# A change to a kernel

A Trainium2 kernel in Tile for eight cores. Each change is traced through the code before it is run; then its result is given, and at the end why.

## The inputs

From the reference program:

~~~python
kernel_name = 'mk_recurrent_d1_jaxref_r8_3e0b0f'
~~~

The reference program's inputs, by name, type and shape, before any split over the cores:

~~~text
L0_attn_x: bfloat16 [8, 512, 128]
L0_attn_Wq: bfloat16 [128, 128]
L0_attn_Wk: bfloat16 [128, 128]
L0_attn_Wv: bfloat16 [128, 128]
L0_attn_Wo: bfloat16 [128, 128]
L0_attn_compressibility: bfloat16 [16, 1, 1]
L0_attn_phase_threshold: bfloat16 [16, 1, 1]
L0_ffn_norm1_w: bfloat16 [128]
L0_ffn_norm2_w: bfloat16 [128]
L0_ffn_wq: bfloat16 [128, 128]
L0_ffn_wk: bfloat16 [128, 128]
L0_ffn_wv: bfloat16 [128, 128]
L0_ffn_wo: bfloat16 [128, 128]
L0_ffn_router_w: bfloat16 [128, 8]
L0_ffn_sh_gate: bfloat16 [128, 256]
L0_ffn_sh_up: bfloat16 [128, 256]
L0_ffn_sh_down: bfloat16 [256, 128]
L0_ffn_e_gate: bfloat16 [8, 128, 256]
L0_ffn_e_up: bfloat16 [8, 128, 256]
L0_ffn_e_down: bfloat16 [8, 256, 128]
~~~

## The kernel

This version passes the check below.

~~~python
import numpy as np
import ml_dtypes
import concourse.bass as bass
import concourse.tile as tile
from concourse import mybir
F32 = mybir.dt.float32
BF = mybir.dt.bfloat16
F16 = mybir.dt.float16
AF = mybir.ActivationFunctionType
OP = mybir.AluOpType
AX = mybir.AxisListType
RSQ8 = 8.0**-0.5
SHIFT = -141.0
LIM_MAX = 127000.0
LIM_MEAN = 1100.0
def input_shard_spec():
    return {"L0_attn_x": (("core_a", "core_b", "hbm"), None, None)}
def _consts():
    p = np.arange(128)
    ident = np.eye(128, dtype=np.float32)
    causal = (p[:, None] <= p[None, :]).astype(np.float32)
    oneB = np.stack([(p % 4 == 3) & (p % 32 < 8), SHIFT * (p % 32 == 3)], axis=1).astype(np.float32)
    maskA = (((p[:, None] % 32) // 16 == np.arange(2)[None, :]) & (p[:, None] % 16 < 8)).astype(np.float32)
    oneA = (((p[:, None] % 32) // 16 == np.arange(2)[None, :]) & (p[:, None] % 16 == 8)).astype(np.float32)
    iota = np.tile(np.arange(8, dtype=np.float32)[None, :], (128, 1))
    selA = np.zeros((16, 2, 128), np.float32)
    for g in range(2):
        for pp in range(128):
            selA[4 * (pp // 32) + 2 * g + (pp % 32) // 16, g, pp] = 1.0
    rowA = np.stack([p % 16 < 8, p % 16 == 8] * 2, axis=1)
    f32 = np.concatenate([oneB, maskA, oneA, iota, rowA, ident], axis=1).astype(np.float32)
    selE = np.zeros((8, 8, 128), np.float32)
    for e in range(8):
        selE[e, e, :] = 1.0
    hsel = (4 * (p // 32) + p % 4)[:, None] == np.arange(16)[None, :]
    bf = np.concatenate([ident, causal, causal, hsel], axis=1)
    b16 = ml_dtypes.bfloat16
    return f32, selA.reshape(16, 256), bf.astype(b16), selE.reshape(8, 1024).astype(b16)
def kernel(tc, ins, outs):
    nc = tc.nc
    out = outs[0]
    cf_np, sA_np, cb_np, sE_np = _consts()
    cf_d = nc.inline_tensor(cf_np, name="consts_f")
    sA_d = nc.inline_tensor(sA_np, name="consts_sa")
    cb_d = nc.inline_tensor(cb_np, name="consts_b")
    sE_d = nc.inline_tensor(sE_np, name="consts_se")
    I = {k[3:]: v[tuple(slice(None) for _ in v.shape)] for k, v in ins.items()}
    with (
        tc.sbuf_pool(name="cst", bufs=1) as cst,
        tc.sbuf_pool(name="wrk", bufs=2) as wrk,
        tc.psum_pool(name="pss", bufs=3) as pss,
        tc.psum_pool(name="psa", bufs=1) as psa,
    ):
        def sb(name, shape, dt=F32):
            return cst.tile(list(shape), dt, name=name)
        def ps2(dt=F32):
            return pss.tile([128, 2, 512 if dt == F32 else 1024], dt, tag="s", name="s")
        def bankof(tag, shape=(128, 512), dt=F32):
            return psa.tile(list(shape), dt, tag=tag, name=tag)
        x = sb("x", [128, 4, 128], BF)
        nc.sync.dma_start(out=x[:], in_=I["attn_x"][0].rearrange("(p t) d -> p t d", t=4))
        cb = sb("cb", cb_np.shape, BF)
        nc.scalar.dma_start(out=cb[:], in_=cb_d[:, :])
        wA = sb("wA", [128, 4, 128], BF)
        small = sb("small", [128, 4], BF)
        nc.scalar.dma_start(out=small[0:16, 2:3], in_=I["attn_compressibility"].rearrange("h a b -> h (a b)"))
        nc.sync.dma_start(out=wA[:, 0, :], in_=I["attn_Wq"][:, :])
        nc.scalar.dma_start(out=small[0:16, 3:4], in_=I["attn_phase_threshold"].rearrange("h a b -> h (a b)"))
        nc.sync.dma_start(out=wA[:, 1, :], in_=I["attn_Wk"][:, :])
        nc.scalar.preload_act_table_set("natural_log_exp_and_others")
        selA = sb("selA", [16, 256])
        nc.sync.dma_start(out=selA[:], in_=sA_d[:, :])
        cf = sb("cf", cf_np.shape)
        nc.sync.dma_start(out=cf[:], in_=cf_d[:, :])
        wB = sb("wB", [128, 4, 128], BF)
        nc.gpsimd.dma_start(out=wA[:, 2, :], in_=I["attn_Wv"][:, :])
        nc.gpsimd.dma_start(out=wB[:, 0, :], in_=I["ffn_wq"][:, :])
        nc.sync.dma_start(out=wB[:, 1, :], in_=I["ffn_wk"][:, :])
        nc.sync.dma_start(out=small[:, 0:1], in_=I["ffn_norm1_w"].unsqueeze(1))
        nc.sync.dma_start(out=wB[:, 2, :], in_=I["ffn_wv"][:, :])
        nc.sync.dma_start(out=wA[:, 3, :], in_=I["attn_Wo"][:, :])
        nc.sync.dma_start(out=wB[:, 3, :], in_=I["ffn_wo"][:, :])
        nc.sync.dma_start(out=small[:, 1:2], in_=I["ffn_norm2_w"].unsqueeze(1))
        rw = sb("rw", [128, 8], BF)
        nc.sync.dma_start(out=rw[:], in_=I["ffn_router_w"][:, :])
        selE = sb("selE", [8, 1024], BF)
        nc.sync.dma_start(out=selE[:], in_=sE_d[:, :])
        gw = sb("gw", [128, 9, 256], BF)
        uw = sb("uw", [128, 9, 256], BF)
        dw = sb("dw", [128, 9, 2, 128], BF)
        nc.sync.dma_start(out=gw[:, 8, :], in_=I["ffn_sh_gate"][:, :])
        nc.sync.dma_start(out=uw[:, 8, :], in_=I["ffn_sh_up"][:, :])
        nc.sync.dma_start(out=dw[:, 8], in_=I["ffn_sh_down"].rearrange("(f p) d -> p f d", p=128))
        oneB, qshift, maskA, oneA, iota = cf[:, 0:1], cf[:, 1:2], cf[:, 2:4], cf[:, 4:6], cf[:, 6:14]
        rowA, identf = cf[:, 14:18], cf[:, 18:146]
        identb, causal, hsel = cb[:, 0:128], cb[:, 128:384], cb[:, 384:400]
        mhalf = sb("mhalf", [128, 2])
        nc.gpsimd.memset(mhalf[:], -0.5)
        wqA = sb("wqA", [128, 2, 128], BF)
        wkA = sb("wkA", [128, 2, 128], BF)
        nc.gpsimd.memset(wqA[:].bitcast(F32), 0.0)
        nc.gpsimd.memset(wkA[:].bitcast(F32), 0.0)
        qkB = sb("qkB", [128, 2, 4, 512], BF)
        wqk = sb("wqk", [128, 2, 4, 8, 4], BF)
        vA = sb("vA", [128, 16, 2, 96], BF)
        vB = sb("vB", [128, 16, 2, 96], F16)
        for v in (vA, vB):
            nc.gpsimd.memset(v[:, :, :, 16:48].bitcast(F32), 0.0)
            for mh in range(2):
                nc.gpsimd.memset(v[:, :, mh, :].rearrange("p a (m c) -> p a m c", c=48)[:, :, :, 8:16], 1.0)
        prologue = tc.manual_schedule()
        prologue.__enter__()
        st = sb("st", [128, 4, 6])
        mv = sb("mv", [128, 4, 2])
        for t in range(4):
            nc.vector.bn_stats(st[:, t, :], x[:, t, :])
        for t in range(4):
            nc.vector.bn_aggr(mv[:, t, :], st[:, t, :])
        vv = sb("vv", [128, 2, 4])
        nc.vector.tensor_scalar(vv[:, 0, :], mv[:, :, 1], 1e-5, None, op0=OP.add)
        nc.vector.tensor_scalar(vv[:, 1, :], mv[:, :, 1], 1.0 + 1e-6, 1e-11, op0=OP.mult, op1=OP.add)
        lv, rr, sv = sb("lv", [128, 2, 4]), sb("rr", [128, 2, 4]), sb("sv", [16, 8])
        nc.scalar.activation(lv[:], vv[:], AF.Ln)
        nc.scalar.activation(sv[:, 0:1], small[0:16, 2:3], AF.Abs)
        nc.scalar.activation(rr[:], lv[:], AF.Exp, scale=-0.5)
        nc.scalar.activation(sv[:, 1:2], sv[:, 0:1], AF.Exp, scale=-1.0)
        nc.scalar.activation(sv[:, 2:3], sv[:, 1:2], AF.Ln, bias=1.0)
        rA, rB = rr[:, 0, :], rr[:, 1, :]
        xn = sb("xn", [128, 4, 128], BF)
        hn = sb("hn", [128, 4, 128])
        xn32 = sb("xn32", [128, 4, 128])
        def xn_op(t):
            nc.vector.tensor_scalar(xn[:, t, :], x[:, t, :], mv[:, t, 0:1], rA[:, t : t + 1], op0=OP.subtract, op1=OP.mult)
        xn_op(0)
        xn_op(1)
        nc.vector.tensor_scalar(sv[:, 3:4], small[0:16, 2:3], 0.0, 1e-6, op0=OP.max, op1=OP.add)
        nc.vector.tensor_tensor(sv[:, 4:5], sv[:, 2:3], sv[:, 3:4], op=OP.add)
        xn_op(2)
        nc.vector.reciprocal(sv[:, 5:6], sv[:, 4:5])
        xn_op(3)
        nc.vector.tensor_scalar(sv[:, 6:7], sv[:, 5:6], RSQ8, None, op0=OP.mult)
        nc.vector.scalar_tensor_tensor(sv[:, 7:8], small[0:16, 3:4], -1.0, sv[:, 5:6], op0=OP.mult, op1=OP.mult)
        for t in range(4):
            nc.vector.tensor_scalar(hn[:, t, :], x[:, t, :], mv[:, t, 0:1], rB[:, t : t + 1], op0=OP.subtract, op1=OP.mult)
        ptw = ps2(BF)
        for n in range(2):
            nc.tensor.transpose(ptw[:, 0, 128 * n : 128 * n + 128], wA[:, n, :], identb)
        for n, dst in enumerate((wqA, wkA)):
            src = ptw[:, 0, 128 * n : 128 * n + 128].rearrange("p (i g c) -> p g i c", i=4, g=2)
            for g in range(2):
                d = dst[:, g, :].rearrange("p (c s) -> p c s", s=16)[:, :, 0:8]
                nc.scalar.activation(d, src[:, g].rearrange("p i (b d) -> p i b d", b=2), AF.Copy)
        pxt = ps2(BF)
        for t in range(4):
            nc.tensor.transpose(pxt[:, 0, 128 * t : 128 * t + 128], xn[:, t, :], identb)
        xT = sb("xT", [128, 512], BF)
        nc.scalar.activation(xT[:].rearrange("c (p t) -> c t p", t=4), pxt[:, 0, 0:512].rearrange("c (t p) -> c t p", t=4), AF.Copy)
        psc = ps2()
        for g in range(2):
            nc.tensor.matmul(psc[:, 0, 2 * g : 2 * g + 2], lhsT=selA[:, 128 * g : 128 * g + 128], rhs=sv[:, 6:8], start=True, stop=True)
        sbA = sb("sbA", [128, 4])
        nc.vector.tensor_tensor(sbA[:], psc[:, 0, 0:4], rowA, op=OP.mult)
        nc.scalar.preload_act_table_set("sigmoid_and_others")
        nrm = sb("nrm", [128, 2])
        nc.gpsimd.tensor_copy(nrm[:, 0:1], small[:, 0:1])
        for n in range(2):
            nc.gpsimd.tensor_copy(wqk[:, n], wB[:, n, :].rearrange("p (i m d) -> p i d m", i=4, m=4))
        nc.gpsimd.tensor_copy(qkB[:, 0].rearrange("p m q -> p (m q)"), qshift.broadcast_to([128, 2048]))
        nc.gpsimd.tensor_copy(qkB[:, 1].rearrange("p m q -> p (m q)"), oneB.broadcast_to([128, 2048]))
        prologue.__exit__(None, None, None)
        qA = sb("qA", [128, 2, 512], BF)
        kA = sb("kA", [128, 4, 512], BF)
        def projA_k(g, b, pk):
            nc.vector.tensor_scalar(kA[:, 2 * g + b, :], pk[:], maskA[:, b : b + 1], oneA[:, b : b + 1], op0=OP.mult, op1=OP.add)
        def projA_k(g, b, pk):
            nc.vector.tensor_scalar(kA[:, 2 * g + b, :], pk, maskA[:, b : b + 1], oneA[:, b : b + 1], op0=OP.mult, op1=OP.add)
        def projA(g):
            pq = bankof("accB")[:]
            pk = ps2()[:, 0, :] if g == 0 else bankof("accA")[:]
            nc.tensor.matmul(pq, lhsT=wqA[:, g, :], rhs=xT[:], start=True, stop=True)
            nc.tensor.matmul(pk, lhsT=wkA[:, g, :], rhs=xT[:], start=True, stop=True)
            nc.vector.tensor_scalar(qA[:, g, :], pq, sbA[:, 2 * g : 2 * g + 1], sbA[:, 2 * g + 1 : 2 * g + 2], op0=OP.mult, op1=OP.add)
            if g == 0:
                nc.scalar.activation(kA[:, 0, :], pk, AF.Identity, bias=oneA[:, 0:1], scale=maskA[:, 0:1])
                return pk
            projA_k(g, 0, pk)
            projA_k(g, 1, pk)
        wvo = sb("wvo", [128, 2, 128], BF)
        hT = sb("hT", [128, 512], BF)
        hL = sb("hL", [128, 512], BF)
        qk2 = sb("qk2", [128, 2, 2, 512], BF)
        def wv_prep(tag):
            ptv = bankof(tag, (128, 1024), BF)
            for n in range(2):
                nc.tensor.transpose(ptv[:, 128 * n : 128 * n + 128], wA[:, 2 + n, :], identb)
            nc.vector.tensor_copy(wvo[:].rearrange("p n c -> p (n c)"), ptv[:, 0:256])
        def h_prep(tag):
            pht = bankof(tag)
            for t in range(4):
                nc.tensor.transpose(pht[:, 128 * t : 128 * t + 128], hn[:, t, :], identf)
            nc.vector.tensor_scalar(hT[:], pht[:], nrm[:, 0:1], None, op0=OP.mult)
            nc.vector.scalar_tensor_tensor(hL[:], pht[:], nrm[:, 0:1], hT[:], op0=OP.mult, op1=OP.subtract)
        def vproj(dst, parts, w, tag):
            pv = bankof(tag)
            for t in range(4):
                for n, lhs in enumerate(parts):
                    nc.tensor.matmul(pv[:, 128 * t : 128 * t + 128], lhsT=lhs[:, 128 * t : 128 * t + 128], rhs=w, start=n == 0, stop=n == len(parts) - 1)
            src = pv[:].rearrange("p (a h m c) -> p a h m c", a=16, h=2, m=2)
            for mh in range(2):
                d = dst[:, :, mh, :].rearrange("p a (m c) -> p a m c", c=48)[:, :, :, 0:8]
                nc.vector.tensor_copy(d, src[:, :, mh])
        def projB(n, tag):
            pq = bankof(tag)
            w = wqk[:, n].rearrange("p i d m -> p (i d m)")
            nc.tensor.matmul(pq[:], lhsT=w, rhs=hT[:], start=True, stop=False)
            nc.tensor.matmul(pq[:], lhsT=w, rhs=hL[:], start=False, stop=True)
            if n == 0:
                nc.vector.tensor_copy(qk2[:, n, 0, :], pq[:])
            else:
                nc.vector.tensor_scalar(qk2[:, n, 0, :], pq[:], 1.0, 0.0, op0=OP.mult, op1=OP.add, accum_out=gd[:, 0:1])
            nc.gpsimd.tensor_tensor(sq[:, n, :], qk2[:, n, 0, :], qk2[:, n, 0, :], op=OP.mult)
            nc.vector.tensor_tensor(qk2[:, n, 1, :], pq[:], qk2[:, n, 0, :], op=OP.subtract)
            scr = tc.dram_tile([2, 128, 512], BF, name=f"scr{n}")
            nc.sync.dma_start(out=scr.rearrange("a p q -> p a q"), in_=qk2[:, n])
            scrs[n] = scr
        scrs = {}
        def spread():
            for n in range(2):
                for r, part in enumerate(((0, 0, 1), (0, 1, 0))[n]):
                    dst = qkB[:].rearrange("(j r) n m q -> j r n (m q)", r=4)[:, r, n]
                    nc.sync.dma_start(out=dst, in_=scrs[n][part].rearrange("(j m) q -> j (m q)", m=4))
        def expert_loads():
            for h in range(2):
                es = slice(4 * h, 4 * h + 4)
                nc.sync.dma_start(out=gw[:, es, :], in_=I["ffn_e_gate"][es].rearrange("e d f -> d e f"))
                nc.sync.dma_start(out=uw[:, es, :], in_=I["ffn_e_up"][es].rearrange("e d f -> d e f"))
                nc.sync.dma_start(
                    out=dw[:, es].rearrange("p e f d -> p (e f) d"),
                    in_=I["ffn_e_down"][es].rearrange("e (f p) d -> p (e f) d", p=128),
                )
        sq = sb("sq", [128, 2, 512], BF)
        gd = sb("gd", [128, 1])
        km = sb("km", [128, 1], BF)
        gh = sb("gh", [16, 8])
        flag = sb("flag", [1, 1], mybir.dt.int32)
        def guard_norms():
            nc.vector.scalar_tensor_tensor(km[:], gd[:], 512.0**-2, gd[:], op0=OP.mult, op1=OP.mult)
            for n, tag in enumerate(("accB", "accA")):
                pn = bankof(tag)
                nc.tensor.matmul(pn[0:16, :], lhsT=hsel, rhs=sq[:, n, :], start=True, stop=True)
                nc.vector.reduce_max(gh[:, n : n + 1], pn[0:16], axis=AX.X)
            pm = bankof("accB")
            nc.tensor.matmul(pm[0:16, 0:1], lhsT=hsel, rhs=km[:], start=True, stop=True)
            nc.vector.scalar_tensor_tensor(gh[:, 2:3], pm[0:16, 0:1], LIM_MAX / LIM_MEAN, gh[:, 1:2], op0=OP.mult, op1=OP.max)
            nc.vector.tensor_tensor(gh[:, 3:4], gh[:, 2:3], gh[:, 0:1], op=OP.mult)
            nc.vector.tensor_scalar(gh[:, 4:5], gh[:, 3:4], LIM_MAX, None, op0=OP.is_gt)
        def guard_flag():
            pf = bankof("accB")
            nc.tensor.matmul(pf[0:1, 0:1], lhsT=gh[:, 4:5], rhs=gh[:, 4:5], start=True, stop=True)
            nc.vector.tensor_copy(flag[:], pf[0:1, 0:1])
        def guard():
            eng = (mybir.EngineType.PE, mybir.EngineType.DVE, mybir.EngineType.SP)
            bad = nc.values_load(flag[0:1, 0:1], engines=eng, min_val=0, max_val=16)
            with tc.If(bad > 0):
                Mx = sb("Mx", [128, 4, 4, 4])
                for m in range(4):
                    for qt in range(4):
                        for p in range(2):
                            ps = ps2()
                            for j in range(2):
                                r = slice(32 * (2 * p + j), 32 * (2 * p + j) + 32)
                                nc.tensor.matmul(ps[:, j, :], lhsT=qkB[r, 0, m, 128 * qt : 128 * qt + 128], rhs=qkB[r, 1, m, :], start=True, stop=True)
                            nc.vector.reduce_max(Mx[:, qt, m, 2 * p : 2 * p + 2], ps[:], axis=AX.X)
                Mb = sb("Mb", [128, 2, 4, 16], BF)
                mv_ = Mx[:].rearrange("p t m i -> p t (m i)")
                nc.vector.tensor_scalar(mv_, mv_, -1.0, SHIFT, op0=OP.mult, op1=OP.add)
                nc.vector.tensor_copy(Mb[:, 0], mv_)
                nc.vector.tensor_tensor(Mb[:, 1], mv_, Mb[:, 0], op=OP.subtract)
                Mt = sb("Mt", [16, 2, 512], BF)
                for n in range(2):
                    pt = ps2(BF)
                    for qt in range(4):
                        nc.tensor.transpose(pt[0:16, 0, 128 * qt : 128 * qt + 128], Mb[:, n, qt, :], identb)
                    nc.vector.tensor_copy(Mt[:, n, :], pt[0:16, 0, 0:512])
                for n in range(2):
                    for m in range(4):
                        nc.sync.dma_start(out=qkB[:].rearrange("(i s) n m q -> i s n m q", s=32)[:, 3 + 4 * n, 0, m, :], in_=Mt[4 * m : 4 * m + 4, n, :])
        acc = {}
        def bank(key, tag):
            if key not in acc:
                acc[key] = bankof(tag)
            return acc[key]
        def vsl(v, kt, i, m):
            return v[:, kt * 4 + i, m // 2, 32 * (m % 2) : 32 * (m % 2) + 32]
        def s_B(hf, m, kp, p):
            ps = ps2()
            for k in range(2):
                kt = 2 * kp + k
                for j in range(2):
                    i = 2 * p + j
                    r = slice(32 * i, 32 * i + 32)
                    nc.tensor.matmul(ps[:, j, 256 * k : 256 * k + 256], lhsT=qkB[r, 1, m, 128 * kt : 128 * kt + 128], rhs=qkB[r, 0, m, 256 * hf : 256 * hf + 256], start=True, stop=True)
            return ps
        def act_B(hf, m, kp, p, ps):
            P = wrk.tile([128, 2, 2, 256], BF, tag="PB", name="PB", bufs=5)
            nc.scalar.activation(P[:].rearrange("p a b c -> p (a b c)"), ps[:].rearrange("p a b -> p (a b)"), AF.Exp, scale=RSQ8)
            return P
        def av_B(hf, m, kp, Ps):
            X = bank(("B", hf), "accB")
            for k in range(2):
                kt = 2 * kp + k
                first, last = (m % 2 == 0 and kt == 0), (m % 2 == 1 and kt == 3)
                for i in range(4):
                    nc.tensor.matmul(X[32 * i : 32 * i + 32, 256 * (m // 2) : 256 * (m // 2) + 256], lhsT=vsl(vB, kt, i, m), rhs=Ps[i // 2][:, i % 2, k, :], start=first, stop=last, skip_group_check=True)
        A_N = (512, 512, 256)
        A_D = (128, 256, 128)
        A_P = (((0, 0, 0, 512),), ((3, 0, 384, 128), (1, 128, 128, 384)), ((2, 0, 256, 256),))
        def s_A(m, p, kind):
            ps = ps2()
            for kt, c, q0, nq in A_P[kind]:
                for j in range(2):
                    i = 2 * p + j
                    r = slice(32 * i, 32 * i + 32)
                    nc.tensor.matmul(ps[:, j, c : c + nq], lhsT=kA[r, m, 128 * kt : 128 * kt + 128], rhs=qA[r, m // 2, q0 : q0 + nq], start=True, stop=True)
            return ps
        def act_A(m, p, kind, ps):
            n = A_N[kind]
            T = wrk.tile([128, 2, 256 if n == 256 else 512], F32, tag=f"T{n}", name="T", bufs=5 if n == 256 else 10)
            nc.scalar.activation(T[:, :, 0:n], ps[:, :, 0:n], AF.Sigmoid, scale=2.0)
            return T
        pool_n = (4, 5, 10, 11)
        def dve_A(m, p, kind, T, pool):
            n, nd = A_N[kind], A_D[kind]
            P = wrk.tile([128, 2, 512], BF, tag="PA", name="PA", bufs=12)
            if pool:
                U = wrk.tile([128, 2, 256], F32, tag="U", name="U", bufs=1)
                nc.gpsimd.tensor_tensor(U[:], T[:], T[:], op=OP.mult)
                nc.gpsimd.tensor_tensor(P[:, :, 0:n], U[:], T[:], op=OP.subtract)
            else:
                nc.vector.scalar_tensor_tensor(P[:, :, 0:n], T[:, :, 0:n], -1.0, T[:, :, 0:n], op0=OP.add, op1=OP.mult)
            mk = causal[:, 0:nd].unsqueeze(1).broadcast_to([128, 2, nd])
            nc.gpsimd.tensor_tensor(P[:, :, 0:nd], P[:, :, 0:nd], mk, op=OP.mult)
            return P
        def av_A(m, p, kind, P):
            X = bank(("A", m // 2), "accA")
            for kt, c, q0, nq in A_P[kind]:
                first = m % 2 == 0 and kt == 0
                last = m % 2 == 1 and kt == 2
                for j in range(2):
                    i = 2 * p + j
                    nc.tensor.matmul(X[32 * i : 32 * i + 32, q0 : q0 + nq], lhsT=vsl(vA, kt, i, m), rhs=P[:, j, c : c + nq], start=first, stop=last, skip_group_check=True)
        ZA = sb("ZA", [128, 16, 32], F16)
        sA = sb("sA", [128, 512])
        def finish_A(mh):
            X = bank(("A", mh), "accA")
            TX = wrk.tile([128, 16, 2, 16], F32, tag="TX", name="TX", bufs=2)
            nc.vector.transpose(TX[:].rearrange("p a b c -> p (a b c)"), X[:])
            rd = wrk.tile([128, 16, 2], F32, tag="rd", name="rd", bufs=2)
            nc.vector.tensor_scalar(rd[:], TX[:, :, :, 8], -2.5e-7, None, op0=OP.add)
            nc.vector.reciprocal(rd[:], rd[:])
            zz = ZA[:].rearrange("p a (h m d) -> p a h m d", h=2, m=2)[:, :, mh]
            nc.vector.tensor_tensor(zz, TX[:, :, :, 0:8], rd[:].unsqueeze(3).broadcast_to([128, 16, 2, 8]), op=OP.mult)
        ctxA = sb("ctxA", [128, 512], F16)
        def ctx_A():
            nc.vector.transpose(ctxA[:], ZA[:].rearrange("p a b -> p (a b)"))
        def post_A():
            cv = ctxA[:].rearrange("c (p t) -> c t p", t=4)
            pa = ps2()
            for t in range(4):
                nc.tensor.matmul(pa[:, 0, 128 * t : 128 * t + 128], lhsT=cv[:, t, :], rhs=wvo[:, 1, :], start=True, stop=True)
            nc.scalar.activation(sA[:], pa[:, 0, :], AF.Copy)
        X2 = sb("X2", [128, 512])
        h2b = sb("h2b", [128, 512], BF)
        xe = sb("xe", [128, 8, 256], BF)
        cw = sb("cw", [128, 2, 8])
        def chain(hf):
            def pb(dt=F32):
                if hf == 0:
                    return ps2(dt)[:, 0, :]
                return bankof("accB", (128, 512) if dt == F32 else (128, 1024), dt)[:]
            def w(name, shape, dt=F32):
                return wrk.tile(list(shape), dt, tag=name, name=name, bufs=2)
            hs = slice(256 * hf, 256 * hf + 256)
            cs = [slice(256 * hf + 128 * t, 256 * hf + 128 * t + 128) for t in range(2)]
            ctx, X = w("ctxB", [128, 256], F16), bank(("B", hf), "accB")
            TX = w("TXB", [128, 2, 8, 2, 16])
            nc.vector.transpose(TX[:].rearrange("p h a b c -> p (h a b c)"), X[:])
            rd = w("rdB", [128, 2, 8, 2])
            nc.vector.reciprocal(rd[:], TX[:, :, :, :, 8])
            Z = w("ZB", [128, 8, 32], F16)
            for mh in range(2):
                zz = Z[:].rearrange("p a (h m d) -> p a h m d", h=2, m=2)[:, :, mh]
                nc.vector.tensor_tensor(zz, TX[:, mh, :, :, 0:8], rd[:, mh].unsqueeze(3).broadcast_to([128, 8, 2, 8]), op=OP.mult)
            nc.vector.transpose(ctx[:], Z[:].rearrange("p a b -> p (a b)"))
            yield
            px = pb()
            for t in range(2):
                nc.tensor.matmul(px[:, 128 * t : 128 * t + 128], lhsT=ctx[:, 128 * t : 128 * t + 128], rhs=wB[:, 3, :], start=True, stop=True)
            nc.vector.tensor_tensor(X2[:, hs], px[:, 0:256], xn32[:].rearrange("p t d -> p (t d)")[:, hs], op=OP.add)
            ms, junk, r2 = w("ms", [128, 2]), w("junk", [128, 256]), w("r2", [128, 2])
            for t in range(2):
                jt = junk[:, 128 * t : 128 * t + 128]
                if hf == 0:
                    nc.vector.scalar_tensor_tensor(jt, X2[:, cs[t]], 1.0 / 128, X2[:, cs[t]], op0=OP.mult, op1=OP.mult, accum_out=ms[:, t : t + 1])
                else:
                    nc.scalar.activation(jt, X2[:, cs[t]], AF.Square, scale=128.0**-0.5, accum_out=ms[:, t : t + 1])
            nc.vector.tensor_scalar(ms[:], ms[:], 1e-6, None, op0=OP.add)
            nc.gpsimd.tensor_tensor(r2[:], ms[:], mhalf[:], op=OP.pow)
            yield
            h2 = w("h2", [128, 256])
            for t in range(2):
                c = slice(128 * t, 128 * t + 128)
                if hf == 0:
                    nc.vector.tensor_scalar(h2[:, c], X2[:, cs[t]], r2[:, t : t + 1], None, op0=OP.mult)
                else:
                    nc.scalar.activation(h2[:, c], X2[:, cs[t]], AF.Copy, scale=r2[:, t : t + 1])
            yield
            ph2 = pb()
            for t in range(2):
                c = slice(128 * t, 128 * t + 128)
                nc.tensor.transpose(ph2[:, c], h2[:, c], identf)
            h2l = w("h2l", [128, 256], BF)
            if hf == 0:
                nc.vector.tensor_scalar(h2b[:, hs], ph2[:, 0:256], nrm[:, 1:2], None, op0=OP.mult)
            else:
                nc.scalar.activation(h2b[:, hs], ph2[:, 0:256], AF.Copy, scale=nrm[:, 1:2])
            nc.vector.scalar_tensor_tensor(h2l[:], ph2[:, 0:256], nrm[:, 1:2], h2b[:, hs], op0=OP.mult, op1=OP.subtract)
            yield
            pl = pb()[:, 0:16].rearrange("p (t e) -> p t e", t=2)
            for t in range(2):
                nc.tensor.matmul(pl[:, t, :], lhsT=h2b[:, cs[t]], rhs=rw[:], start=True, stop=False)
                nc.tensor.matmul(pl[:, t, :], lhsT=h2l[:, 128 * t : 128 * t + 128], rhs=rw[:], start=False, stop=True)
            lg, mx, ix = w("lg", [128, 2, 8]), w("mx", [128, 2, 8]), w("ix", [128, 2, 8], mybir.dt.uint32)
            nc.vector.tensor_copy(lg[:], pl)
            for t in range(2):
                nc.vector.max(mx[:, t, :], lg[:, t, :])
            ee, th = w("ee", [128, 2, 8]), w("th", [128, 2, 8])
            nc.vector.tensor_tensor(ee[:], mx[:], mx[:, :, 0:1].broadcast_to([128, 2, 8]), op=OP.subtract)
            yield
            nc.scalar.activation(th[:], ee[:], AF.Tanh, scale=0.5)
            for t in range(2):
                nc.vector.max_index(ix[:, t, :], mx[:, t, :], lg[:, t, :])
            ixf = w("ixf", [128, 2, 2])
            nc.vector.tensor_copy(ixf[:], ix[:, :, 0:2])
            oh = w("oh", [128, 2, 2, 8])
            io = iota.unsqueeze(1).broadcast_to([128, 2, 8])
            for k in range(2):
                nc.vector.tensor_tensor(oh[:, k], io, ixf[:, :, k : k + 1].broadcast_to([128, 2, 8]), op=OP.is_equal)
            yield
            om, sm, dd, u = w("om", [128, 2, 8]), w("sm", [128, 2]), w("dd", [128, 2]), w("u", [128, 2])
            nc.vector.tensor_scalar(om[:], th[:], -1.0, 1.0, op0=OP.mult, op1=OP.add)
            nc.vector.reciprocal(om[:], om[:])
            nc.vector.scalar_tensor_tensor(om[:], th[:], 1.0, om[:], op0=OP.add, op1=OP.mult)
            nc.vector.reduce_sum(sm[:], om[:], axis=AX.X)
            nc.vector.reciprocal(sm[:], sm[:])
            nc.vector.scalar_tensor_tensor(dd[:], om[:, :, 1], -1.0, sm[:], op0=OP.add, op1=OP.mult)
            yield
            nc.scalar.activation(u[:], dd[:], AF.Tanh, scale=-0.5)
            yield
            w12 = w("w12", [128, 2, 2])
            nc.vector.tensor_scalar(w12[:, :, 0], u[:], 0.5, 0.5, op0=OP.mult, op1=OP.add)
            nc.vector.tensor_scalar(w12[:, :, 1], u[:], -0.5, 0.5, op0=OP.mult, op1=OP.add)
            for k in range(2):
                nc.vector.tensor_tensor(oh[:, k], oh[:, k], w12[:, :, k : k + 1].broadcast_to([128, 2, 8]), op=OP.mult)
            if hf == 1:
                nc.vector.tensor_tensor(cw[:], oh[:, 0], oh[:, 1], op=OP.add)
                return
            cmb = w("cmb", [128, 2, 8], BF)
            nc.vector.tensor_tensor(cmb[:], oh[:, 0], oh[:, 1], op=OP.add)
            yield
            pct, cT = pb(BF), w("cT", [8, 256], BF)
            for t in range(2):
                nc.tensor.transpose(pct[0:8, 128 * t : 128 * t + 128], cmb[:, t, :], identb)
            nc.vector.tensor_copy(cT[:], pct[0:8, 0:256])
            for g in range(2):
                yield
                pc = ps2()
                for k in range(4):
                    e = 4 * g + k
                    nc.tensor.matmul(pc[:, k // 2, 256 * (k % 2) : 256 * (k % 2) + 256], lhsT=selE[:, 128 * e : 128 * e + 128], rhs=cT[:], start=True, stop=True)
                pcv = pc[:].rearrange("p a (b n) -> p (a b) n", b=2)
                nc.vector.tensor_tensor(xe[:, 4 * g : 4 * g + 4, :], pcv, h2b[:, hs].unsqueeze(1).broadcast_to([128, 4, 256]), op=OP.mult)
        every = [sb(f"every{h}", [128, 8, 256], BF) for h in range(2)]
        mine = [sb(f"mine{h}", [128, 256], BF) for h in range(2)]
        eorder = [8] + list(range(8))
        xf = x[:].rearrange("p t d -> p (t d)")
        ov = out.rearrange("r (p t) d -> p r t d", t=4)
        units = []
        units += [("A", m, p, kind) for m in range(4) for kind in range(3) for p in range(2)]
        for g in range(2):
            units += [("B", g, m, kp, p) for m in range(4) for kp in range(2) for p in range(2)]
        with tc.manual_schedule():
            pk0 = projA(0)
            h_prep("accA")
            projA_k(0, 1, pk0)
            todo = {}
            def at(step, f, *a):
                todo.setdefault(step, []).append((f, a))
            def pool_misc():
                nc.gpsimd.tensor_copy(nrm[:, 1:2], small[:, 1:2])
                for t in range(4):
                    nc.gpsimd.tensor_scalar(xn32[:, t, :], x[:, t, :], mv[:, t, 0:1], rA[:, t : t + 1], op0=OP.subtract, op1=OP.mult)
            ch = [chain(0), chain(1)]
            def step_chain(hf):
                next(ch[hf], None)
            def stt(n):
                state["P", n] = dve_A(*units[n][1:], state.pop(("T", n)), n in pool_n)
            def flush_A(n0):
                for n in (n0, n0 + 1):
                    av_A(*units[n][1:], state.pop(("P", n)))
            at(30, pool_misc)
            at(-1, projB, 0, "accB")
            at(1, projB, 1, "accA")
            at(1, spread)
            at(3, projA, 1)
            at(5, vproj, vB, (hT, hL), wB[:, 2, :], "accA")
            at(6, wv_prep, "accB")
            at(8, guard_norms)
            at(9, vproj, vA, (xT,), wvo[:, 0, :], "accA")
            at(11, guard_flag)
            dve_n = [n for n in range(24) if n not in pool_n]
            for n, stp in zip(dve_n, (9, 10, 12, 13, 15, 16, 18, 19, 21, 22, 23, 24, 25, 26, 28, 29, 31, 32, 34, 35)):
                at(stp, stt, n)
            for n in pool_n:
                at(n + 1, stt, n)
            at(13, guard)
            at(13, expert_loads)
            for k, stp in enumerate((14, 17, 17, 21, 24, 24, 27, 29, 30, 33, 36, 38)):
                at(stp, flush_A, 2 * k)
            at(25, finish_A, 0)
            at(39, finish_A, 1)
            for stp in (42, 44, 46, 47, 48, 49, 50, 51, 52, 53, 54, 55):
                at(stp, step_chain, 0)
            at(45, ctx_A)
            state = {}
            def s_of(n):
                if n < len(units) and n not in state:
                    u = units[n]
                    state[n] = (s_A if u[0] == "A" else s_B)(*u[1:])
            s_of(0)
            s_of(1)
            for f, a in todo.pop(-1):
                f(*a)
            for n in range(len(units)):
                s_of(n + 2)
                u = units[n]
                if u[0] == "A":
                    state["T", n] = act_A(*u[1:], state.pop(n))
                else:
                    state["P", n] = act_B(*u[1:], state.pop(n))
                    if u[4]:
                        at(n + 1, av_B, *u[1:4], (state.pop(("P", n - 1)), state.pop(("P", n))))
                for f, a in sorted(todo.pop(n, []), key=lambda z: z[0] is not av_B):
                    f(*a)
            for k in sorted(todo):
                for f, a in todo[k]:
                    f(*a)
            with tc.collective(replica_groups=[list(range(8))], shared_outs=[every[0][:], every[1][:]], sems=2) as cc:
                def down(hf, py, hh, e, first, last):
                    for f in range(2):
                        for tt in range(2):
                            nc.tensor.matmul(py[:, 128 * tt : 128 * tt + 128], lhsT=hh[:, 256 * f + 128 * tt : 256 * f + 128 * tt + 128], rhs=dw[:, e, f, :], start=first and f == 0 and tt == 0, stop=last and f == 1, skip_group_check=True)
                def final(hf, fin):
                    hs = slice(256 * hf, 256 * hf + 256)
                    gg = wrk.tile([128, 256], F32, tag="gg", name="gg")
                    nc.scalar.activation(gg[:], fin[:], AF.Silu)
                    eng = (nc.gpsimd, nc.vector)[hf]
                    eng.tensor_tensor(gg[:], gg[:], sA[:, hs], op=OP.mult)
                    eng.tensor_tensor(mine[hf][:], gg[:], xf[:, hs], op=OP.add)
                    cc.remote_dma_broadcast_einops(every[hf][:], mine[hf][:], remote_sem=cc.sems[hf], repeat="R p f -> S p R f")
                fin = [wrk.tile([128, 256], F32, tag=f"fin{h}", name=f"fin{h}", bufs=1) for h in range(2)]
                def gu(k):
                    hf, n = divmod(k, 9)
                    e = eorder[n]
                    hs = slice(256 * hf, 256 * hf + 256)
                    pr = ps2()
                    pg, pu = pr[:, 0, :], pr[:, 1, :]
                    src = xe[:, e, :] if e < 8 and hf == 0 else h2b[:, hs]
                    for f in range(2):
                        nc.tensor.matmul(pg[:, 256 * f : 256 * f + 256], lhsT=gw[:, e, 128 * f : 128 * f + 128], rhs=h2b[:, hs], start=True, stop=True)
                    for f in range(2):
                        nc.tensor.matmul(pu[:, 256 * f : 256 * f + 256], lhsT=uw[:, e, 128 * f : 128 * f + 128], rhs=src, start=True, stop=True)
                    sg = wrk.tile([128, 512], BF, tag="sg", name="sg", bufs=4)
                    nc.scalar.activation(sg[:], pg, AF.Silu)
                    return pu, sg
                def mul(pu, sg):
                    hh = wrk.tile([128, 512], BF, tag="hh", name="hh", bufs=4)
                    nc.vector.tensor_tensor(hh[:], pu, sg[:], op=OP.mult)
                    return hh
                py0 = bankof("accA")
                def dn(k, hh):
                    hf, n = divmod(k, 9)
                    e = eorder[n]
                    if hf == 0:
                        down(0, py0, hh, e, n == 0, n == 8)
                        if n == 8:
                            nc.vector.tensor_tensor(fin[0][:], py0[:, 0:256], X2[:, 0:256], op=OP.add)
                            final(0, fin[0])
                        return
                    py = bankof("accB" if n % 2 == 0 else "accA")
                    down(1, py, hh, e, True, True)
                    if n == 0:
                        nc.vector.tensor_tensor(fin[1][:], py[:, 0:256], X2[:, 256:512], op=OP.add)
                    elif n in (1, 3, 5, 7):
                        ys = wrk.tile([128, 256], F32, tag="ys", name="ys", bufs=3)
                        for t in range(2):
                            nc.scalar.activation(ys[:, 128 * t : 128 * t + 128], py[:, 128 * t : 128 * t + 128], AF.Copy, scale=cw[:, t, e : e + 1])
                        if n == 1:
                            nc.gpsimd.tensor_copy(fin1b[:], ys[:])
                        else:
                            nc.gpsimd.tensor_tensor(fin1b[:], fin1b[:], ys[:], op=OP.add)
                    else:
                        for t in range(2):
                            c = slice(128 * t, 128 * t + 128)
                            nc.vector.scalar_tensor_tensor(fin[1][:, c], py[:, c], cw[:, t, e : e + 1], fin[1][:, c], op0=OP.mult, op1=OP.add)
                        if n == 8:
                            nc.vector.tensor_tensor(fin[1][:], fin[1][:], fin1b[:], op=OP.add)
                            final(1, fin[1])
                fin1b = wrk.tile([128, 256], F32, tag="fin1b", name="fin1b", bufs=1)
                step_chain(1)
                chain_at = {1: 1, 2: 1, 4: 1, 5: 1, 6: 1, 7: 1, 8: 1, 9: 1}
                live, hhs = {}, {}
                for k in range(18 + 2):
                    if k < 18:
                        live[k] = gu(k)
                    if 0 <= k - 2 < 18:
                        dn(k - 2, hhs.pop(k - 2))
                    for _ in range(chain_at.get(k, 0)):
                        step_chain(1)
                    if k == 4:
                        post_A()
                    if k < 18:
                        hhs[k] = mul(*live.pop(k))
                for hf in range(2):
                    cc.wait_inc(cc.sems[hf], 16, acquire=[every[hf][:]])
                    for q in range(2):
                        (nc.sync, nc.scalar)[q].dma_start(out=ov[:, 4 * q : 4 * q + 4, 2 * hf : 2 * hf + 2, :], in_=every[hf][:, 4 * q : 4 * q + 4, :].rearrange("p r (t d) -> p r t d", t=2))
~~~

## The check

Each version is built for the chip and then run in the instruction-level simulator with its race detector on. The run must end, and the outputs must be finite and agree with the reference within bounds. A version can fail by a data race, a semaphore race, a deadlock, NaN or inf, wrong values, a read of memory that it has not written, or a refusal by the build. The simulator fills memory that was never written with NaN and refuses most reads of bytes that still belong to an earlier tile. Tile gives a tile its slot at its first write; tiles of one tag take their slots in the order in which the code first writes them, while other ready work may be reordered; a deadlock over slots is found when the kernel is built.

## Change 1, to the kernel above

~~~diff
--- before.py
+++ after.py
@@ -18,7 +18,7 @@
 def _consts():
     p = np.arange(128)
     ident = np.eye(128, dtype=np.float32)
-    causal = (p[:, None] <= p[None, :]).astype(np.float32)
+    causal = np.where(p[:, None] <= p[None, :], 0.0, -1e30).astype(np.float32)
     oneB = np.stack([(p % 4 == 3) & (p % 32 < 8), SHIFT * (p % 32 == 3)], axis=1).astype(np.float32)
     maskA = (((p[:, None] % 32) // 16 == np.arange(2)[None, :]) & (p[:, None] % 16 < 8)).astype(np.float32)
     oneA = (((p[:, None] % 32) // 16 == np.arange(2)[None, :]) & (p[:, None] % 16 == 8)).astype(np.float32)
@@ -249,6 +249,7 @@
                 pn = bankof(tag)
                 nc.tensor.matmul(pn[0:16, :], lhsT=hsel, rhs=sq[:, n, :], start=True, stop=True)
                 nc.vector.reduce_max(gh[:, n : n + 1], pn[0:16], axis=AX.X)
+        def guard_sums():
             pm = bankof("accB")
             nc.tensor.matmul(pm[0:16, 0:1], lhsT=hsel, rhs=km[:], start=True, stop=True)
             nc.vector.scalar_tensor_tensor(gh[:, 2:3], pm[0:16, 0:1], LIM_MAX / LIM_MEAN, gh[:, 1:2], op0=OP.mult, op1=OP.max)
@@ -321,25 +322,26 @@
                 for j in range(2):
                     i = 2 * p + j
                     r = slice(32 * i, 32 * i + 32)
-                    nc.tensor.matmul(ps[:, j, c : c + nq], lhsT=kA[r, m, 128 * kt : 128 * kt + 128], rhs=qA[r, m // 2, q0 : q0 + nq], start=True, stop=True)
+                    nc.tensor.matmul(ps[:, j, c : c + nq], lhsT=kA[r, m, 128 * kt : 128 * kt + 128], rhs=qA[r, m // 2, q0 : q0 + nq], start=True, stop=False, skip_group_check=True)
+            nd = A_D[kind]
+            for j in range(2):
+                nc.tensor.matmul(ps[:, j, 0:nd], lhsT=identb, rhs=causal[:, 0:nd], start=False, stop=True, skip_group_check=True)
             return ps
         def act_A(m, p, kind, ps):
             n = A_N[kind]
-            T = wrk.tile([128, 2, 256 if n == 256 else 512], F32, tag=f"T{n}", name="T", bufs=5 if n == 256 else 10)
+            T = wrk.tile([128, 2, 256 if n == 256 else 512], F32, tag=f"T{n}", name="T", bufs=4 if n == 256 else 11)
             nc.scalar.activation(T[:, :, 0:n], ps[:, :, 0:n], AF.Sigmoid, scale=2.0)
             return T
-        pool_n = (4, 5, 10, 11)
+        pool_n = (4, 5, 10, 11, 16, 17, 22, 23)
         def dve_A(m, p, kind, T, pool):
-            n, nd = A_N[kind], A_D[kind]
-            P = wrk.tile([128, 2, 512], BF, tag="PA", name="PA", bufs=12)
+            n = A_N[kind]
+            P = wrk.tile([128, 2, 512], BF, tag="PA", name="PA", bufs=11)
             if pool:
                 U = wrk.tile([128, 2, 256], F32, tag="U", name="U", bufs=1)
                 nc.gpsimd.tensor_tensor(U[:], T[:], T[:], op=OP.mult)
                 nc.gpsimd.tensor_tensor(P[:, :, 0:n], U[:], T[:], op=OP.subtract)
             else:
                 nc.vector.scalar_tensor_tensor(P[:, :, 0:n], T[:, :, 0:n], -1.0, T[:, :, 0:n], op0=OP.add, op1=OP.mult)
-            mk = causal[:, 0:nd].unsqueeze(1).broadcast_to([128, 2, nd])
-            nc.gpsimd.tensor_tensor(P[:, :, 0:nd], P[:, :, 0:nd], mk, op=OP.mult)
             return P
         def av_A(m, p, kind, P):
             X = bank(("A", m // 2), "accA")
@@ -513,25 +515,26 @@
             at(1, projB, 1, "accA")
             at(1, spread)
             at(3, projA, 1)
-            at(5, vproj, vB, (hT, hL), wB[:, 2, :], "accA")
-            at(6, wv_prep, "accB")
+            at(6, vproj, vB, (hT, hL), wB[:, 2, :], "accB")
+            at(7, wv_prep, "accA")
             at(8, guard_norms)
-            at(9, vproj, vA, (xT,), wvo[:, 0, :], "accA")
-            at(11, guard_flag)
+            at(10, guard_sums)
+            at(11, vproj, vA, (xT,), wvo[:, 0, :], "accA")
+            at(12, guard_flag)
+            at(13, guard)
+            at(13, expert_loads)
             dve_n = [n for n in range(24) if n not in pool_n]
-            for n, stp in zip(dve_n, (9, 10, 12, 13, 15, 16, 18, 19, 21, 22, 23, 24, 25, 26, 28, 29, 31, 32, 34, 35)):
+            for n, stp in zip(dve_n, (13, 14, 15, 16, 18, 19, 20, 22, 23, 24, 25, 26, 28, 29, 31, 32)):
                 at(stp, stt, n)
             for n in pool_n:
                 at(n + 1, stt, n)
-            at(13, guard)
-            at(13, expert_loads)
-            for k, stp in enumerate((14, 17, 17, 21, 24, 24, 27, 29, 30, 33, 36, 38)):
+            for k, stp in enumerate((17, 19, 19, 22, 25, 25, 27, 29, 29, 32, 35, 35)):
                 at(stp, flush_A, 2 * k)
-            at(25, finish_A, 0)
-            at(39, finish_A, 1)
+            at(26, finish_A, 0)
+            at(36, finish_A, 1)
             for stp in (42, 44, 46, 47, 48, 49, 50, 51, 52, 53, 54, 55):
                 at(stp, step_chain, 0)
-            at(45, ctx_A)
+            at(38, ctx_A)
             state = {}
             def s_of(n):
                 if n < len(units) and n not in state:
~~~

### Trace

1. The hunks in order.
 - `_consts`: `causal` goes from 1/0 to 0/-1e30. It sits twice in `cb` (bf16), so the view `causal` stays `cb[:, 128:384]`.
 - `guard_norms` is split. The `pm` part becomes `guard_sums`, bank `accB`, `gh` columns 2 to 4.
 - `s_A`: the score matmuls get `stop=False, skip_group_check=True`. A new matmul of `identb` and `causal` goes into `ps[:, j, 0:nd]` with `start=False`.
 - `act_A`: T512 bufs 10 to 11, T256 bufs 5 to 4.
 - `pool_n`: eight units.
 - `dve_A`: PA bufs 12 to 11; the mask multiply on gpsimd is removed.
 - - Schedule: `vproj` vB, `wv_prep`, `guard_sums`, `vproj` vA, `guard_flag`, `guard`, `expert_loads`, the `stt` steps, the flushes, `finish_A` and `ctx_A` move.

2. Mask constant and operands. `lhsT=identb` is [128,128] bf16 and `rhs=causal[:, 0:nd]` is [128,nd] bf16, both in `cb`, loaded by the scalar-queue DMA at the start. The product is causal[i,q] plus sums of 0 times -1e30, which are zeros. In the masked places the PSUM value is about -1e30, and Sigmoid with scale 2.0 sees -2e30, which is finite in fp32 and gives 0. Then (T-1)·T is 0, and the Pool form T·T-T is 0 too. For nd=256 the second copy of the triangle covers columns 128:256, the diagonal block of the second piece of kind 1. No NaN arises here, and no other line reads `causal`.

3. Does each score group keep its written-bits until the mask matmul? Each `ps[:, j, :]` is 512 fp32, one 2 KiB bank. The Trainium skill's PSUM page says that a matmul with the first flag clears the bits of the whole bank over the quadrants written, and that one without it adds where the bit is set and overwrites where it is clear.
 - Kind 0, m=0, p=0: `((0, 0, 0, 512),)`. One start matmul sets the bits of columns 0:512; the mask on 0:128 adds. Sound.
 - Kind 2: `((2, 0, 256, 256),)`. One start matmul on 0:256; the mask on 0:128 adds. Sound.
 - Kind 1: `((3, 0, 384, 128), (1, 128, 128, 384))`. For j=0, the kt=3 matmul starts, writes columns 0:128 and sets their bits. Then the kt=1 matmul, also `start=True`, same bank and all 128 output partitions, clears the bits of the bank and sets only 128:512. Columns 0:128 keep data with clear bits. The mask matmul with nd=256 and `start=False` therefore overwrites 0:128 with 0/-1e30 and adds on 128:256. The same holds for j=1 in its own bank.

4. Is the clearing really as wide as a bank where this is run? The unchanged `down` gives a test: `start=first and f == 0 and tt == 0`. Its tt=1 matmul writes columns 128:256 with no start, into `accA` or `accB`, whose bits earlier groups set. Its first write must overwrite, and that needs the tt=0 start to have cleared columns it does not write. The passing result of that code rests on bank-wide clearing, so step 3 stands.

5. What follows in values? For all eight kind-1 units (n = 2, 3, 8, 9, 14, 15, 20, 21) the scores of keys 384:512 against queries 384:512 are lost. Allowed pairs get score 0, so T=0.5 and P=-0.25, the largest magnitude that (T-1)·T can have. Masked pairs get 0 as they should. `av_A` adds this into columns 384:512 of X, numerator and denominator alike, and `finish_A` normalises it. The result stays finite: the denominator only gains magnitude. Is it small enough to hide? `LIM_MAX = 127000.0` and `SHIFT = -141.0` in the other attention point to query and key products of large size. If attention A has such scores, its true weights fall steeply away from score 0, and up to 128 false weights of the maximum outweigh the true ones in those queries. The input scale itself is not printed.

6. PA slots (11). By step 16, units 4, 5, 10, 11, 0, 1, 2, 3 are live: 8. Step 17 adds 16 and flushes 0, 1: 9, then 7. Step 18 adds 6 and 17: 9. Step 19 adds 7 (10) and flushes four: 6. Steps 20 and 22 bring 8, less two: 6. Step 23 adds 12 and 22: 8; step 24 adds 13 and 23: 10; step 25 adds 14: 11, then flushes 8 to 11: 7. Step 26 gives 8, step 27 gives 6, and step 29 peaks at 8. Eleven suffice, and each flush follows its `stt` in the list.

7. T512 slots (11): at step 13 units 0, 1, 2, 3, 6, 7, 8, 9, 12, 13 are live, 10, before `stt` of 0. Steps 14 and 15 peak at 10 again, and by step 18 the peak is 9. T256: each Pool unit is consumed at n+1, so two are live at most. The Pool units are now exactly kind 2, so `U[128,2,256]` matches `T[:]`. One T512 of 4 KiB is added, while one T256 of 2 KiB and one PA of 2 KiB are dropped: no growth.

8. accA/accB order. Step 3 `projA(1)`; 6 vB on `accB`; 7 `wv_prep` on `accA`; 8 norms on both; 10 sums on `accB`; 11 vA on `accA`, after `wvo` is written at 7; 12 flag on `accB`; 13 guard reads `flag`. The A accumulator first takes `accA` at 17. `finish_A(0)` at 26 follows the flush of 8 to 11 at 25 and precedes the flush of 12, 13 at 27. `finish_A(1)` at 36 follows 35, and `ctx_A` at 38 follows it. No cycle appears.

9. Neighbours of the new matmul on PE: a 32-row tile, then a full-array matmul into the same bank. The PSUM page states the row-tile hazard for different row tiles of one tiling mode. The tensor-engine page says matmuls start and complete in program order; the Trainium skill does not say more of this mix. The possible collision ranks below step 3, which needs no timing.

10. Forecast: slots, banks and order close. The certain fault is the kind-1 overwrite, present on every schedule: finite but false weights for the last 128 queries, so wrong values are to be expected. What could still save it is a loose bound over small scores, which step 5 makes unlikely.

Verdict before the run: it gives wrong values (chance of passing: 6 in 100).

### Result

The version deadlocked.

~~~text
concourse.bass_interp.DeadlockException: Deadlock detected!
Tile T_653 (needed by I-654, InstActivation from kernel.py::333) is waiting for a slot of tag 'T512' of pool 'wrk' (bufs=11); all of that tag's slots are held by T_287, T_296, T_317, T_324, T_358, T_382, T_393, T_407, T_446, T_462, T_644.
Tile s_478 (needed by I-476, BassTileConditionalBlock from kernel.py::265) is waiting for a slot of tag 's' (without tag= or offset=, a tile's tag is its name) of pool 'pss' (bufs=3); only 1 of that tag's slots is held (by s_455), but this control-flow block can't start until as many are free as its body uses.
If the tiles on a line above must be live at the same time, raise bufs= for their tag or give some of them another tag.
Core 0, ins I-631, InstDMACopy from kernel.py::235 deadlocked waiting for instruction I-476, BassTileConditionalBlock from kernel.py::265 to start in instruction I-631
Core 0, ins I-632, InstDMACopy from kernel.py::236 deadlocked waiting for instruction I-631, InstDMACopy from kernel.py::235 to start in instruction I-632
Core 0, ins I-633, InstDMACopy from kernel.py::237 deadlocked waiting for instruction I-632, InstDMACopy from kernel.py::236 to start in instruction I-633
Core 0, ins I-634, InstDMACopy from kernel.py::235 deadlocked waiting for instruction I-633, InstDMACopy from kernel.py::237 to start in instruction I-634
Core 0, ins I-635, InstDMACopy from kernel.py::236 deadlocked waiting for instruction I-634, InstDMACopy from kernel.py::235 to start in instruction I-635
Core 0, ins I-636, InstDMACopy from kernel.py::237 deadlocked waiting for instruction I-635, InstDMACopy from kernel.py::236 to start in instruction I-636
Core 0, ins I-638, InstTensorScalarPtr from kernel.py::344 deadlocked waiting for instruction I-476, BassTileConditionalBlock from kernel.py::265 to start in instruction I-638
[cut]
~~~

## Trying a fix

`T_653` finds all 11 `T512` slots held; the If at line 265 finds an `s` slot held by `s_455`, likely unit 15's scores. The list for step 13 now runs `guard` before `stt` of 0, so I-638 waits for the If. No `T512` tile has then been consumed: units 0 to 3, 6 to 9, 12, 13, 14 hold 11, and unit 15 needs a twelfth before its `s` slot frees for the If. The printed message is cut after I-638. One T release must precede the If; restoring that order gives it without a larger pool. Step 3 rightly found a second fault, still hidden: kind 1's second `start=True` clears the bits of columns 0:128. Only the piece at column 0 may start; the other pieces overwrite through clear bits.

~~~diff
--- before.py
+++ after.py
@@ -323,5 +323,5 @@
                     i = 2 * p + j
                     r = slice(32 * i, 32 * i + 32)
-                    nc.tensor.matmul(ps[:, j, c : c + nq], lhsT=kA[r, m, 128 * kt : 128 * kt + 128], rhs=qA[r, m // 2, q0 : q0 + nq], start=True, stop=False, skip_group_check=True)
+                    nc.tensor.matmul(ps[:, j, c : c + nq], lhsT=kA[r, m, 128 * kt : 128 * kt + 128], rhs=qA[r, m // 2, q0 : q0 + nq], start=c == 0, stop=False, skip_group_check=True)
             nd = A_D[kind]
             for j in range(2):
@@ -522,6 +522,4 @@
             at(11, vproj, vA, (xT,), wvo[:, 0, :], "accA")
             at(12, guard_flag)
-            at(13, guard)
-            at(13, expert_loads)
             dve_n = [n for n in range(24) if n not in pool_n]
             for n, stp in zip(dve_n, (13, 14, 15, 16, 18, 19, 20, 22, 23, 24, 25, 26, 28, 29, 31, 32)):
@@ -529,4 +527,6 @@
             for n in pool_n:
                 at(n + 1, stt, n)
+            at(13, guard)
+            at(13, expert_loads)
             for k, stp in enumerate((17, 19, 19, 22, 25, 25, 27, 29, 29, 32, 35, 35)):
                 at(stp, flush_A, 2 * k)
~~~

With unit 0 consumed before the If, units 1 to 3, 6 to 9 and 12 to 15 fill exactly 11 slots, so both outstanding score tiles can be read and all three `s` slots freed. PA peaks at 11 of 11 at step 25, also without margin. Kind 1 now starts once per bank and its mask adds on 0:256. Pool sizes are untouched. The remaining risks are these exact counts and the mask matmul's full-array write beside row tiles. Chance of passing: 83 in 100.

The patched version passed the check.

The run confirms that the three edits together let the version build and give right values; it was not run on a chip. The order of step 13 cures the slot cycle for the check and adds no wait beyond the one needed. It gives up only the guard's place ahead of `stt` of 0. The `start=c == 0` edit rests on the PSUM rule, as no run tested it alone. The counts of 11 leave no spare slot in `T512` or `PA`.

## Why change 1 failed

As the message puts it for tag `s`, this control-flow block can't start until as many slots are free as its body uses. The kernel before the change met it because the `stt` calls of units 0 to 3 stood at steps 9, 10, 12 and 13, all ahead of `guard`: those four had been consumed, so units 14 and 15 brought `T512` to eight of ten.

The second fault rests on the written-bits rule of the PSUM page: a start clears the bits of the whole bank over the quadrants written, and a later write without one overwrites there. The old kind-1 pieces were safe with two starts, because nothing accumulated onto them afterwards; the mask matmul was the first write that did.

On a chip. The build stops while the instructions are being ordered, so no program exists and nothing reaches a chip.

The trace in hindsight. Steps 7, 8 and 10 went wrong. Step 7 wrote "Steps 14 and 15 peak at 10 again", taking `stt` of 0 as free to run in step 13. It did not ask what precedes it there: `at(13, guard)`. Step 8 checked accA, accB and the order of `wvo`, `flag`, `finish_A` and `ctx_A`, and closed with "No cycle appears"; the `ps2()` tiles inside the If and the score tile from `s_of(n + 2)` were not counted.

The printed steps and order of the `at` calls, `s_of(n + 2)`, the engines tuple with DVE, the 11 slots of `T512` and `bufs=3` for `pss` were enough to find the cycle by reading.

Step 3's kind-1 overwrite is a second fault by the PSUM page, but the failing version never ran, since the build stopped first. The patched version lacks it and passes, though no run shows what the overwrite alone would have done. Step 10's "slots, banks and order close" was false, and so was its forecast of wrong values as the result.

To carry over. When a change delays the readers of a buffered tag past a `tc.If`, count the tag's live tiles with every reader that stands behind the block on one of its engines still pending, and check that no tile of a tag the block needs is freed only by work that waits on those readers.
